# A change to a kernel

A Trainium2 kernel in raw Bass. Each change is traced through the code before it is run; then its result is given, and at the end why.

## The inputs

The reference program's inputs, by name, type and shape:

~~~text
L0_attn_x: float32 [2, 2048, 512]
L0_attn_Wq: float32 [512, 2048]
L0_attn_Wk: float32 [512, 2048]
L0_attn_Wv: float32 [512, 2048]
L0_attn_Wa: float32 [512, 16]
L0_attn_ba: float32 [16]
L0_attn_Wb: float32 [512, 16]
L0_attn_bb: float32 [16]
L0_attn_Wg: float32 [512, 2048]
L0_attn_Wo: float32 [2048, 512]
L0_attn_qcw: float32 [2048, 4]
L0_attn_qcb: float32 [2048]
L0_attn_kcw: float32 [2048, 4]
L0_attn_kcb: float32 [2048]
L0_attn_vcw: float32 [2048, 4]
L0_attn_vcb: float32 [2048]
L0_attn_ln_w: float32 [128]
L0_attn_ln_b: float32 [128]
L0_ffn_topk_idx: int32 [2, 256, 4]
L0_ffn_topk_weight: float32 [2, 256, 4]
L0_ffn_gate_weight: float32 [16, 352, 512]
L0_ffn_up_weight: float32 [16, 352, 512]
L0_ffn_down_weight: float32 [16, 512, 352]
~~~

## The kernel

This version passes the check below. Parts that the changes do not touch are left out, as marked.

~~~python
from contextlib import ExitStack
import concourse.bass as bass
import concourse.mybir as mybir
F32 = mybir.dt.float32
F32R = mybir.dt.float32r
I32 = mybir.dt.int32
ALU = mybir.AluOpType
ACT = mybir.ActivationFunctionType
P = 128
B, T, HID = 2, 2048, 512
H, D = 16, 128
KS = 4
NT = B * T
KC = HID // P
C = 128
G = 4
GT = G * C
GROUPS = T // GT
NG = NT // GT
NH = B * H
E, I, TOPK = 16, 352, 4
# ... lines 22 to 24 left out
SB = 16
TB = 32
NB = P // SB
STEPS = 38
UNROLL = 3
CHAIN = {1: 0, 6: 1, 8: 2, 11: 3, 15: 4, 18: 5, 19: 6, 22: 7, 23: 8, 26: 9, 30: 10, 36: 11}
PIECES = [len(range(-(-48 * i // STEPS), -(-48 * (i + 1) // STEPS))) for i in range(STEPS)]
PJ_OF = [[0, 1, 2, 0], [1, 2, 0, 1], [2, 0, 1, 2], [0, 1, 2, 1]]
# ... lines 33 to 43 left out
PLACE_AT = {30: (0, 1), 7: (2, 3)}
TN_PLACE_AT = 6
# ... lines 46 to 51 stand in the diff
def wait(eng, sem, value):
    if isinstance(value, int) and value <= 0:
        return
    eng.wait_ge(sem, value)
def fixed(eng, value, most):
    return value if isinstance(value, int) else eng.snap(eng.to_reg(value), max_val=most)
def loop(eng, n, turn):
    turn(0)
    with eng.Fori(1, n) as i:
        turn(i)
def program(nc, x, Wq, Wk, Wv, Wab, bab, Wg, Wo, taps, ln_w, ln_b, topk_idx, topk_weight, gate_up, down, out):
# ... lines 63 to 70 stand in the diff
        scale_d = nc.dram_tensor("scale_d", (NG, H, GT), F32, kind="Internal").ap()
        oT_d = nc.dram_tensor("oT_d", (NH, P, T), F32, kind="Internal").ap()
        base_d = nc.dram_tensor("base_d", (P // SB, 2, SB, G * SB), F32, kind="Internal").ap()
        x_rows = x.rearrange("b t n -> (b t) n")
        out_rows = out.rearrange("b t n -> (b t) n")
        ident = sb("ident", [P, 2, P])
        pow_half = sb("pow_half", [P, G])
        moe = sb("moe", [P, GT // P, HID])
        bank = [ctx.enter_context(nc.psum_tensor(f"bank{i}", [P, 512], F32)) for i in range(8)]
        x0 = (sb("x0_hi", [P, KC, GT], F32R), sb("x0_lo", [P, KC, GT], F32R))
# ... lines 81 to 92 stand in the diff
    TT = GT // P
    with ExitStack() as ctx:
        def sb(name, shape, dt=F32):
            return ctx.enter_context(nc.sbuf_tensor(name, shape, dt))
        def sem(name):
            return ctx.enter_context(nc.semaphore(name))
        x_hi, x_lo = x0
        w_hi, w_lo = w_cut
# ... lines 101 to 133 left out
        x_loaded = sem("x_loaded")
# ... lines 135 to 138 left out
        xn_done = sem("xn_done")
# ... lines 140 to 163 left out
        h_done = sem("h_done")
        h_hi_done = sem("h_hi_done")
# ... lines 166 to 171 stand in the diff
        END = E // 2 - 1
        def parts(g):
            return (x_hi, x_lo) if isinstance(g, int) and g == 0 else (xT_hi, xT_lo)
        block = ctx.enter_context(nc.Block())
        @block.sync
        def _(sp):
            def load_x(g):
                sp.dma_start(x_in[:], x_rows[bass.ds(g * GT, GT), :].rearrange("(i p) n -> p i n", p=P))\
                  .then_inc(x_loaded, 16)
            def load_expert(i):
                e = fixed(sp, i & (E - 1), E - 1)
                wait(sp, gu_lo_done, i)
                sp.dma_start(gu_raw[:], gate_up[bass.ds(e, 1)].rearrange("o (k p) n -> p (o k) n", p=P))\
                  .then_inc(gu_loaded, 16)
                wait(sp, dn_lo_done, i)
                sp.dma_start(dn_raw[:, 0:2], down[bass.ds(e, 1), 0:2 * P].rearrange("o (k p) n -> p (o k) n", p=P))\
                  .then_inc(dn_loaded, 16)
                sp.dma_start(dn_raw[0:I - 2 * P, 2], down[bass.ds(e, 1), 2 * P:I].rearrange("o p n -> (o p) n"))\
                  .then_inc(dn_loaded, 16)
            def store(g):
                hi, lo = parts(g)
                wait(sp, hi_done, g * TT + TT)
                sp.dma_start(xT_hi_d[bass.ds(g, 1)].rearrange("o p k t -> (o p) k t"), hi[:].bitcast(F32))\
                  .then_inc(xT_stored, 16)
                wait(sp, ab_done, g + 1)
                wait(sp, lo_done, g * TT + TT)
                sp.dma_start(xT_lo_d[bass.ds(g, 1)].rearrange("o p k t -> (o p) k t"), lo[:].bitcast(F32))\
                  .then_inc(xT_stored, 16)
                for part, dst in enumerate(gates_d[0:2]):
                    sp.dma_start(dst[bass.ds(g, 1)].rearrange("o h t -> (o h) t"), ab[part * H:(part + 1) * H, :])\
                      .then_inc(ab_stored, 16)
                wait(sp, gam_done, (g + 1) * G)
                sp.dma_start(gates_d[2][bass.ds(g, 1)].rearrange("o h t -> (o h) t"), gam[:].rearrange("h c t -> h (c t)"))\
                  .then_inc(ab_stored, 16)
# ... lines 206 to 211 stand in the diff
            wait(sp, dn_cleared, 1)
            load_expert(0)
# ... lines 214 to 224 stand in the diff
                load_expert(2 * j + 2)
                store(j)
            wait(sp, xn_done, END * TT)
            load_expert(2 * END + 1)
            load_x(END)
# ... lines 230 to 235 stand in the diff
            pool.memset(ident[:], 0.0).then_inc(const_built, 1)
            pool.memset(pow_half[:], -0.5).then_inc(const_built, 1)
            wait(pool, const_built, 2)
            for c in range(2):
                pool.affine_select(out=ident[:, c], in_=ident[:, c], compare_op=ALU.not_equal, fill=1.0, base=0,
# ... lines 241 to 243 left out
            def cut_low(e, q):
                wait(pool, dn_hi_done, e + 1)
                pool.tensor_tensor(dn_lo[:, q], dn_raw[:], dn_hi[:, q].bitcast(F32), ALU.subtract)\
                    .then_inc(dn_lo_done, 1)
            def deviation(g):
                wait(pool, veps_done, 2 * g + 2)
                pool.tensor_tensor(rstd[:], veps[:], pow_half[:], ALU.pow).then_inc(rstd_done, 1)
            def low(g, tiles):
                hi, lo = parts(g)
                for i in tiles:
# ... lines 254 to 257 left out
                    pool.tensor_tensor(lo[:, :, cols], xT[:, :, cols], hi[:, :, cols].bitcast(F32),
                                       ALU.subtract).then_inc(lo_done, 1)
# ... lines 260 to 266 stand in the diff
                        n = IC[m][1]
# ... lines 268 to 273 stand in the diff
                        cut_low(e + 1, 1 - q)
                    if group and q == 0:
# ... lines 276 to 283 stand in the diff
                pool.tensor_tensor(w_lo[:, i], w_raw[:, i], w_hi[:, i].bitcast(F32), ALU.subtract).then_inc(w_lo_done, 1)
            turn(END, final=True)
        @block.vector
        def _(dve):
            def statistics(g):
                last = TT - 1
                for i in range(TT):
                    if i == 0:
                        wait(dve, x_loaded, g * 16 + 16)
# ... lines 293 to 335 left out
            def cut_low(e, q):
                wait(dve, gu_hi_done, e + 1)
                dve.tensor_tensor(gu_lo[:, q], gu_raw[:], gu_hi[:, q].bitcast(F32), ALU.subtract)\
                   .then_inc(gu_lo_done, 1)
            cut_low(0, 0)
            gammas(0)
            def turn(j, group=True, final=False):
                for q in range(2):
                    e = 2 * j + q
                    for m in range(NM):
                        n = IC[m][1]
                        wait(dve, gated_done, NM * e + m + 1)
                        wait(dve, h_lo_done, NM * e)
                        dve.tensor_tensor(h[0:n, m], gated[0:n, m % 2], bank[2 * (m % 2) + 1][0:n, :], ALU.mult)\
                           .then_inc(h_done, 1)
                    if not (final and q == 1):
                        cut_low(e + 1, 1 - q)
                    if group and q == 0:
                        statistics(j)
                    if final and q == 1:
                        gammas(j)
                    for t in range(TT):
                        wait(dve, down_done, TT * e + t + 1)
                        wait(dve, moe_done, TT * e + 1)
                        dve.scalar_tensor_tensor(out=moe[:, t], in0=DOWN[t][:], scalar=route[:, t, bass.ds(e, 1)],
                                                 in1=moe[:, t], op0=ALU.mult, op1=ALU.add).then_inc(moe_done, 1)
                    if group and q == 0:
                        normalise(j)
                    if group and q == 1 and not final:
                        gammas(j)
# ... lines 366 to 370 left out
        def _(act):
            def cut_high(e, q):
                wait(act, gu_loaded, 16 * e + 16)
                act.activation(gu_hi[:, q], gu_raw[:], ACT.Copy).then_inc(gu_hi_done, 1)
                wait(act, dn_loaded, 32 * e + 32)
                act.activation(dn_hi[:, q], dn_raw[:], ACT.Copy).then_inc(dn_hi_done, 1)
            def take(g, tiles):
                for i in tiles:
# ... lines 379 to 386 left out
                    act.activation(parts(g)[0][:, :, cols], tile, ACT.Copy).then_inc(hi_done, 1)
            def gates(g):
                wait(act, z_done, g + 1)
                wait(act, ab_stored, g * 64)
                act.activation(ab[:], PREP[0][0:2 * H, :], ACT.Sigmoid, bias=bab_s[:, 0:1]).then_inc(ab_done, 1)
            take(0, range(TT))
# ... lines 393 to 399 stand in the diff
                        n = IC[m][1]
                        wait(act, gu_done, NM * e + m + 1)
                        wait(act, h_done, NM * e + max(m - 1, 0))
                        act.activation(gated[0:n, m % 2], bank[2 * (m % 2)][0:n, :], ACT.Silu).then_inc(gated_done, 1)
# ... lines 404 to 417 stand in the diff
                act.activation(w_hi[:, i], w_raw[:, i], ACT.Copy).then_inc(w_hi_done, 1)
            turn(END, final=True)
        @block.tensor
        def _(pe):
            def turn_tiles(g, tiles):
                for i in tiles:
                    wait(pe, xn_done, g * TT + i + 1)
# ... lines 425 to 440 left out
            def turn(j, group=True, final=False):
                for q in range(2):
# ... lines 443 to 445 left out
                    for m in range(NM):
# ... lines 447 to 450 left out
                        for u in range(2):
                            dst = bank[2 * (m % 2) + u][0:n, :]
# ... lines 453 to 466 left out
                    for m in range(NM):
# ... lines 468 to 472 left out
                        for t in range(TT):
                            dst, rows = DOWN[t][:], slice(t * P, (t + 1) * P)
# ... lines 475 to 480 left out
                    if group and q == 1 and not final:
                        gates(j)
            turn(0, group=False)
# ... lines 484 to 490 stand in the diff
        def sb(name, shape, dt=F32):
            return ctx.enter_context(nc.sbuf_tensor(name, shape, dt))
        def sem(name):
            return ctx.enter_context(nc.semaphore(name))
# ... lines 495 to 497 left out
        sel = sb("sel", [P, G, SB])
# ... lines 499 to 506 stand in the diff
        conv = [sb(f"conv{i}", [P, GT + KS - 1]) for i in range(3)]
# ... lines 508 to 530 left out
        TT = sb("TT", [P, 3, G, C])
# ... lines 532 to 543 left out
        oT = sb("oT", [P, GT])
        oG = sb("oG", [P, GT])
        PJ, WL, WH, TR, CO = bank[0:3], bank[3], bank[4], bank[5], bank[6:8]
# ... lines 547 to 549 left out
        x_loaded = [sem(f"hx_loaded{g}") for g in range(GROUPS)]
        w_loaded = [sem(f"w_loaded{i}") for i in range(NPROJ)]
        tap_loaded = sem("tap_loaded")
        alpha_loaded = [sem(f"alpha_loaded{i}") for i in range(2)]
        beta_loaded = [sem(f"beta_loaded{i}") for i in range(2)]
# ... lines 555 to 560 stand in the diff
        mid_done = sem("mid_done")
# ... lines 562 to 568 left out
        silu_done = sem("silu_done")
        tanh_done = sem("tanh_done")
# ... lines 571 to 585 left out
        wlo_done = sem("wlo_done")
# ... lines 587 to 598 left out
        conv_done = sem("conv_done")
# ... lines 600 to 613 left out
        def turns(eng, turn):
# ... lines 615 to 617 left out
            turn(eng, -1, 3, 11, False, True, True, True, True, False)
            for g in range(GROUPS):
                turn(eng, 0, g, g, True, True, True, True, True, g > 0)
            with nc.Fori(1, NH - 1, UNROLL, engines=bass.OrderedEngineSet([eng.engine]), hint_back_edge=True) as h3:
                for j in range(UNROLL):
# ... lines 623 to 630 stand in the diff
            return at
# ... lines 632 to 637 left out
        def cut_head(hh, g):
# ... lines 639 to 645 stand in the diff
        def _(sp):
            def load_x(b, g):
                group = b * GROUPS + g
                sp.dma_start(x_hi[g][:].bitcast(F32), xT_hi_d[group]).then_inc(x_loaded[g], 16)
                sp.dma_start(x_lo[g][:].bitcast(F32), xT_lo_d[group]).then_inc(x_loaded[g], 16)
            def load_w(i, h):
                sp.dma_start(w_raw[:, i], weights[i][:, bass.ds(h * D, D)].rearrange("(k p) n -> p k n", p=P))\
                  .then_inc(w_loaded[i], 16)
# ... lines 654 to 675 left out
            def spread(hh, g, d):
                at = counter(hh, g)
                for half in range(2):
                    if half == 0:
                        sp.wait_ge(lc_done, at(1, d + 1))
                    sp.dma_start(base_d[:, half], Lc[:].rearrange("p c t -> p (c t)")).then_inc(base_stored, 16)
                sp.wait_ge(base_stored, at(32, d + 1))
# ... lines 683 to 689 stand in the diff
                if not (isinstance(hh, int) and after[0] >= NH):
                    wait(sp, s_done, at(4, 0, 1))
                    load_gamma(*after)
# ... lines 693 to 700 stand in the diff
                    sp.wait_ge(decay_done, at(1, 5))
# ... lines 702 to 708 stand in the diff
                        sp.wait_ge(wlo_done, hh * NPROJ + (i + 1))
# ... lines 710 to 715 stand in the diff
                    sp.dma_start(oT_d[bass.ds(where, 1), :, gw * GT:(gw + 1) * GT].rearrange("o p t -> (o p) t"), oG[:])\
                      .then_inc(o_stored, 16)
# ... lines 718 to 721 left out
            sp.dma_start(lnw[:], ln_w).then_inc(ln_loaded, 16)
            sp.dma_start(lnb[:], ln_b).then_inc(ln_loaded, 16)
# ... lines 724 to 745 left out
            for g in range(GROUPS):
                turn(H - 2, g, x_next={1: 0, 2: 1, 3: 2}.get(g))
            for g in range(GROUPS):
                turn(H - 1, g, x_next={0: 3}.get(g))
            batch[0] = 1
            with sp.Fori(H, NH - 2) as hh:
# ... lines 752 to 762 stand in the diff
            n = 0
# ... lines 764 to 766 left out
            pool.memset(oT[:, 0:P], 0.0).then_inc(built, 1)
            pool.memset(q_gamma[:, 0, 0:1], 0.0).then_inc(x_loaded[0], 32)
# ... lines 769 to 771 left out
            part = oT[:, 0:P].rearrange("p (q r) -> p q r", r=TB)[:, :, 0:SB]
            pool.memset(part, 1.0).then_inc(built, 1)
            n += 1
            blocks = same[:].rearrange("p (q r) -> p q r", r=SB)
# ... lines 776 to 789 left out
            def cut_low(i, value):
# ... lines 791 to 797 stand in the diff
                    if s in SOLVE_AT and (proj if s > STEPS // 2 else inv):
# ... lines 799 to 837 left out
                    if ln and s == OG_AT:
                        pool.wait_ge(oT_done, at(1, 0))
                        wait(pool, o_stored, at(16, -1))
                        pool.wait_ge(gate_done, at(1, 0))
                        pool.tensor_tensor(oG[:], oT[:], gT[:, (n - 1) % 6], ALU.mult).then_inc(oG_done, 1)
# ... lines 843 to 848 stand in the diff
            dve.memset(S[:], 0.0).then_inc(s_done, 1)
            for c in range(G):
                dve.tensor_reduce(sel[:, c], ident[:, 0].rearrange("p (q i) -> p i q", i=SB), mybir.AxisListType.X,
                                  ALU.add).then_inc(sel_built, 1)
# ... lines 853 to 855 left out
            dve.tensor_reduce(same_c[:], same[:].rearrange("p (q t) -> p t q", t=TB), mybir.AxisListType.X, ALU.add)\
               .then_inc(compact_built, 1)
# ... lines 858 to 864 stand in the diff
                    if late and s == AT_AT:
# ... lines 866 to 870 left out
                    if g == 0 and s == 0 and proj and not (isinstance(hh, int) and hh < 0):
# ... lines 872 to 877 stand in the diff
                        for c in range(G):
                            dve.bn_stats(stats[:, c], o[:, (g - 1) % 2, c]).then_inc(stats_done, 1)
                    if ln and s == K_AT:
                        dve.wait_ge(stats_done, at(4, 0))
                    if late and s == K_AT:
# ... lines 883 to 966 left out
        def _(act):
            def cut_high(i, loads):
                act.wait_ge(w_loaded[i], loads)
# ... lines 970 to 976 stand in the diff
                w32 = WH[:, GT // 2:GT // 2 + GT // 8].rearrange("p (c t) -> p c t", c=G // 2)
                for s in range(STEPS):
                    if s == VSILU_AT and inv:
                        act.wait_ge(conv_done, at(9, 4))
                        wait(act, v_turned, at(1, 1))
                        act.activation(vT[:, n % 3], conv[2][:, 0:GT], ACT.Silu, bias=tap[:, 2, KS:KS + 1])\
                           .then_inc(silu_done, 1)
                        act.wait_ge(proj_done, at(NPROJ, 4))
# ... lines 985 to 1070 left out
                    if proj and s == QSILU_AT:
# ... lines 1072 to 1074 left out
                        act.activation(qT[:, (n + 4) % 3], conv[1][:, 0:GT], ACT.Silu, bias=tap[:, 1, KS:KS + 1])\
                           .then_inc(silu_done, 1)
                    if ln and s == OT_AT:
                        act.wait_ge(o_turned, at(1, 0))
                        wait(act, oG_done, at(1, -1))
                        act.activation(oT[:], TR[:], ACT.Identity, bias=lnb[:, 0:1], scale=lnw[:, 0:1])\
                           .then_inc(oT_done, 1)
                    if (g, s) in CUT_AT and cut_head(hh, g) is not None:
                        i = CUT_AT[g, s]
# ... lines 1084 to 1093 stand in the diff
                def bank_waits(i):
                    back, user = PJ_FREED[g][i]
                    if user == 3:
                        wait(pe, tanh_done, at(1, 5 - back))
                    else:
                        wait(pe, conv_done, at(9, 4 - back, 3 * user + 3))
                def project_some(pieces):
                    for _ in range(pieces):
                        i, j = divmod(sent[0], 3 * KC)
                        k, part = divmod(j, 3)
                        sent[0] += 1
                        dst = PJ[PJ_OF[g][i]][:]
                        if j == 0:
                            bank_waits(i)
                            if i == 0 and not (isinstance(hh, int) and hh < 0 and g == 0):
                                pe.wait_ge(x_loaded[g], (((hh + 1) >> 4) + 1) * 32)
                            if not (isinstance(hh, int) and hh < 0):
# ... lines 1111 to 1116 stand in the diff
                    if v == 0 and inv:
                        pe.wait_ge(tn_done, at(2, 3, 1))
                        if late:
                            pe.wait_ge(at_done, at(1, 2))
                    if v == 0 and mid:
# ... lines 1122 to 1170 left out
                def chain_step(k):
                    c, r = divmod(k, 3)
                    w = CO[c % 2]
                    first, final = g == 0 and c == 0, g == 3 and c == 3
# ... lines 1175 to 1204 left out
                for s in range(STEPS):
                    if late and s == A_AT:
                        pe.wait_ge(silu_done, at(3, 1, 2))
# ... lines 1208 to 1212 left out
                        last.then_inc(a_done, 1)
                    if s in VISIT_AT:
# ... lines 1215 to 1224 stand in the diff
                        if inv:
                            pe.wait_ge(lt_done, at(1, 4))
                        wait(pe, oT_done, at(1, -1))
                        for c in range(G - 1 if g == 2 else G):
                            last = pe.transpose(TR[:, chunk(c)], kT[:, (n + 1) % 6, chunk(c)], ident[:, 0])
                        last.then_inc(k_turned, 1)
                    if late and s == VT_AT:
                        pe.wait_ge(silu_done, at(3, 2))
# ... lines 1233 to 1246 left out
                    if ln and s == ON_TURN_AT:
# ... lines 1248 to 1250 left out
                        elif late:
                            pe.wait_ge(v_done, at(1, 2))
                        wait(pe, oT_done, at(1, -1))
                        for c in range(G):
# ... lines 1255 to 1278 stand in the diff
        o_lo_done = sem("o_lo_done")
        tile_done = sem("tile_done")
        x_moe_done = sem("x_moe_done")
# ... lines 1282 to 1333 stand in the diff
        @block.vector
        def _(dve):
# ... lines 1336 to 1342 stand in the diff
                if isinstance(j, int) and j < MOE_PAIRS:
                    dve.tensor_tensor(x_t[:, q], x_t[:, q], moe[:, 2 * j + q], ALU.add).then_inc(x_moe_done, 1)
                    wait(dve, x_moe_done, 2 * j + q + 1)
                wait(dve, tile_done, 2 * j + q + 1)
                wait(dve, y_stored[q], 16 * j)
                dve.tensor_tensor(y[:, q], bank[q][:], x_t[:, q], ALU.add).then_inc(y_done, 1)
            def turn(j, last=False):
                cut(j, 1)
                finish(j, 0)
                if not last:
# ... lines 1353 to 1362 stand in the diff
                turn(j)
            turn(PAIRS - 1, last=True)
        @block.tensor
        def _(pe):
            def turn(j):
                for q in range(2):
                    wait(pe, o_hi_done, 2 * j + q + 1)
# ... lines 1370 to 1380 stand in the diff
    import numpy as np
    import concourse.bacc as bacc
    from concourse import mybir as _mybir
    from concourse.bass_utils import run_bass_kernel_spmd
    a = {n.removeprefix("L0_"): np.asarray(v) for n, v in inputs.items()}
# ... lines 1386 to 1408 left out
~~~

## The check

Each version is built for the chip and then run in the instruction-level simulator with its race detector on. The run must end, and the outputs must be finite and agree with the reference within bounds. A version can fail by a data race, a semaphore race, a deadlock, NaN or inf, wrong values, a read of memory that it has not written, or a refusal by the build. The simulator fills memory that was never written with NaN and refuses most reads of bytes that still belong to an earlier tile. The race detector takes semaphore waits and drains, with what follows from them, as order. Queue order serves between TensorE's matmuls and transposes, except in the row-tile case below; on another engine it does not order a compute instruction's write after an earlier compute instruction's read, whatever the distance. It also counts as data races, when nothing orders them, two engines on one PSUM bank and 32-partition quadrant, reads included; two matmuls from different row tiles of one tiling mode into one bank and quadrant; and two Pool instructions in which different Q7 cores both read or both write the same 16 partitions, the cores being counted from each operand's start partition. A wait on an engine's compute instruction covers its earlier compute instructions. Most reads of SBUF or PSUM bytes last written under another tensor's name are refused, padding included.

## Change 1, to the kernel above

~~~diff
--- before.py
+++ after.py
@@ -46,6 +46,9 @@
 MT32_AT, TT64_AT, MT64_AT, TT128_AT = 21, 4, 27, 6
 O_AT = {16: 0, 28: 1, 29: 2, 1: 3}
 TAP_AT = {14: 0, 17: 1, 28: 2}
+TILES, TILE0 = 4, 4
+TILE_CUT_AT = {12: (0, 1), 22: (1, 1), 31: (2, 1), 4: (3, 0)}
+TILE_AT = 2
 CUT_AT = {(3, 20): 0, (3, 23): 1, (3, 36): 2, (0, 18): 3}
 SOLVE_PER = 2 * (SB - 1)
 BUILT = 12
@@ -63,8 +66,8 @@
     with ExitStack() as ctx:
         def sb(name, shape, dt=F32):
             return ctx.enter_context(nc.sbuf_tensor(name, shape, dt))
-        xT_hi_d = nc.dram_tensor("xT_hi_d", (NG, P, KC, GT), F32, kind="Internal").ap()
-        xT_lo_d = nc.dram_tensor("xT_lo_d", (NG, P, KC, GT), F32, kind="Internal").ap()
+        xT_hi_d = nc.dram_tensor("xT_hi_d", (NG + GROUPS, P, KC, GT), F32, kind="Internal").ap()
+        xT_lo_d = nc.dram_tensor("xT_lo_d", (NG + GROUPS, P, KC, GT), F32, kind="Internal").ap()
         alpha_d = nc.dram_tensor("alpha_d", (NG, H, GT), F32, kind="Internal").ap()
         beta_d = nc.dram_tensor("beta_d", (NG, H, GT), F32, kind="Internal").ap()
         gamma_d = nc.dram_tensor("gamma_d", (NG, H, G * (1 + C)), F32, kind="Internal").ap()
@@ -81,12 +84,16 @@
         w_raw = sb("w_raw", [P, 4, KC, D])
         w_cut = (sb("w_hi", [P, 4, KC, D], F32R), sb("w_lo", [P, 4, KC, D], F32R))
         weights = (Wk, Wq, Wv, Wg)
-        inputs = (x_rows, Wab, bab, topk_idx, topk_weight, gate_up, down)
+        wo_rows = Wo.rearrange("(r k p) n -> r p k n", p=P, k=KC)
+        inputs = (x_rows, wo_rows, Wab, bab, topk_idx, topk_weight, gate_up, down)
         prepare(nc, bank, ident, pow_half, moe, x0, w_raw, w_cut, weights, inputs, (xT_hi_d, xT_lo_d), (alpha_d, beta_d, gamma_d, scale_d))
-        heads(nc, bank, ident, pow_half, xT_hi_d, xT_lo_d, (alpha_d, beta_d, gamma_d, scale_d), base_d, oT_d, x0, w_raw, w_cut, weights, taps, ln_w, ln_b)
-        project(nc, bank, moe, x_rows, oT_d, Wo, out_rows)
+        x_hi = [x0[0]] + [sb(f"hx_hi{g}", [P, KC, GT], F32R) for g in range(1, GROUPS)]
+        x_lo = [x0[1]] + [sb(f"hx_lo{g}", [P, KC, GT], F32R) for g in range(1, GROUPS)]
+        heads(nc, bank, ident, pow_half, xT_hi_d, xT_lo_d, (alpha_d, beta_d, gamma_d, scale_d), base_d, oT_d, x_hi, x_lo, w_raw, w_cut, weights, taps, ln_w, ln_b,
+              x_rows, out_rows)
+        project(nc, bank, moe, x_rows, oT_d, x_hi, x_lo, w_raw, w_cut, out_rows)
 def prepare(nc, bank, ident, pow_half, moe, x0, w_raw, w_cut, weights, inputs, xT_d, gates_d):
-    x_rows, Wab, bab, topk_idx, topk_weight, gate_up, down = inputs
+    x_rows, wo_rows, Wab, bab, topk_idx, topk_weight, gate_up, down = inputs
     xT_hi_d, xT_lo_d = xT_d
     DOWN, PREP = (bank[4], bank[5], bank[2], bank[3]), bank[6:8]
     NM = len(IC)
@@ -166,6 +173,10 @@
         h_lo_done = sem("h_lo_done")
         down_done = sem("down_done")
         moe_done = sem("moe_done")
+        wo_loaded = sem("wo_loaded")
+        wo_hi_done = sem("wo_hi_done")
+        wo_lo_done = sem("wo_lo_done")
+        wo_stored = sem("wo_stored")
         w_loaded = sem("pw_loaded")
         w_hi_done = sem("pw_hi_done")
         w_lo_done = sem("pw_lo_done")
@@ -206,6 +217,13 @@
                 wait(sp, scale_done, g + 1)
                 sp.dma_start(gates_d[3][bass.ds(g, 1)].rearrange("o h t -> (o h) t"), scale[:].rearrange("h c t -> h (c t)"))\
                   .then_inc(ab_stored, 16)
+            def load_wo(r):
+                wait(sp, wo_lo_done, 4 * r)
+                sp.dma_start(w_raw[:].rearrange("p k c d -> p k (c d)"), wo_rows[r]).then_inc(wo_loaded, 16)
+            def store_wo(r):
+                for part, done, dst in ((w_hi, wo_hi_done, xT_hi_d), (w_lo, wo_lo_done, xT_lo_d)):
+                    wait(sp, done, 4 * r + 4)
+                    sp.dma_start(dst[NG + r], part[:].bitcast(F32).rearrange("p k c d -> p k (c d)")).then_inc(wo_stored, 16)
             load_x(0)
             sp.dma_start(wab[:], Wab.rearrange("(k p) n -> p k n", p=P)).then_inc(small_loaded, 16)
             sp.dma_start(bab_s[:], bab).then_inc(small_loaded, 16)
@@ -214,11 +232,24 @@
             sp.dma_start(idx[:], topk_idx.rearrange("(t p) k -> p t k", p=P)).then_inc(top_loaded, 16)
             sp.dma_start(top_w[:], topk_weight.rearrange("(t p) k -> p t k", p=P)).then_inc(top_loaded, 16)
             store(0)
+            load_wo(0)
             load_expert(1)
             load_expert(2)
+            store_wo(0)
+            load_wo(1)
+            wait(sp, xn_done, TT)
+            load_expert(3)
+            load_x(1)
+            store_wo(1)
+            load_wo(2)
+            load_expert(4)
+            store(1)
+            store_wo(2)
+            load_wo(3)
+            store_wo(3)
             for i in range(4):
                 sp.dma_start(w_raw[:, i], weights[i][:, 0:D].rearrange("(k p) n -> p k n", p=P)).then_inc(w_loaded, 16)
-            with sp.Fori(1, END) as j:
+            with sp.Fori(2, END) as j:
                 wait(sp, xn_done, j * TT)
                 load_expert(2 * j + 1)
                 load_x(j)
@@ -230,6 +261,7 @@
             store(END)
             wait(sp, xT_stored, NG * 32)
             wait(sp, ab_stored, NG * 64)
+            wait(sp, wo_stored, GROUPS * 32)
         @block.gpsimd
         def _(pool):
             pool.memset(dn_raw[:, 2], 0.0).then_inc(dn_cleared, 1)
@@ -260,7 +292,13 @@
             deviation(0)
             low(0, range(TT))
             cut_low(0, 0)
-            def turn(j, group=True, final=False):
+            def wo_low(r, blocks):
+                for i in blocks:
+                    wait(pool, wo_stored, 32 * r)
+                    wait(pool, wo_hi_done, 4 * r + i + 1)
+                    pool.tensor_tensor(w_lo[:, i], w_raw[:, i], w_hi[:, i].bitcast(F32), ALU.subtract)\
+                        .then_inc(wo_lo_done, 1)
+            def turn(j, group=True, final=False, wo=False):
                 for q in range(2):
                     e = 2 * j + q
                     for m in range(NM):
@@ -268,6 +306,8 @@
                         wait(pool, h_hi_done, NM * e + m + 1)
                         pool.tensor_tensor(h_lo[0:n, m], h[0:n, m], h_hi[0:n, m].bitcast(F32), ALU.subtract)\
                             .then_inc(h_lo_done, 1)
+                        if wo:
+                            wo_low(e, ((0,), (1,), (2, 3))[m])
                         if final and q == 1 and m < 2:
                             low(j, (2 * m, 2 * m + 1))
                     if not (final and q == 1):
@@ -276,8 +316,9 @@
                         deviation(j)
                     if group and q == 1 and not final:
                         low(j, range(TT))
-            turn(0, group=False)
-            with pool.Fori(1, END) as j:
+            turn(0, group=False, wo=True)
+            turn(1, wo=True)
+            with pool.Fori(2, END) as j:
                 turn(j)
             wait(pool, w_hi_done, 4)
             for i in range(4):
@@ -393,7 +434,12 @@
             cut_high(0, 0)
             wait(act, small_loaded, 32)
             gates(0)
-            def turn(j, group=True, final=False):
+            def wo_high(r, blocks):
+                for i in blocks:
+                    wait(act, wo_stored, 32 * r)
+                    wait(act, wo_loaded, 16 * r + 16)
+                    act.activation(w_hi[:, i], w_raw[:, i], ACT.Copy).then_inc(wo_hi_done, 1)
+            def turn(j, group=True, final=False, wo=False):
                 for q in range(2):
                     e = 2 * j + q
                     for m in range(NM):
@@ -404,14 +450,17 @@
                         wait(act, h_done, NM * e + m + 1)
                         wait(act, down_done, TT * e)
                         act.activation(h_hi[0:n, m], h[0:n, m], ACT.Copy).then_inc(h_hi_done, 1)
+                        if wo:
+                            wo_high(e, ((0,), (1,), (2, 3))[m])
                         if group and q == 1 and m < 2:
                             take(j, (2 * m, 2 * m + 1))
                     if not (final and q == 1):
                         cut_high(e + 1, 1 - q)
                     if group and q == 1:
                         gates(j)
-            turn(0, group=False)
-            with act.Fori(1, END) as j:
+            turn(0, group=False, wo=True)
+            turn(1, wo=True)
+            with act.Fori(2, END) as j:
                 turn(j)
             wait(act, w_loaded, 64)
             for i in range(4):
@@ -484,7 +533,8 @@
             with pe.Fori(1, END) as j:
                 turn(j)
             turn(END, final=True)
-def heads(nc, bank, ident, pow_half, xT_hi_d, xT_lo_d, gates_d, base_d, oT_d, x0, w_raw, w_cut, weights, taps, ln_w, ln_b):
+def heads(nc, bank, ident, pow_half, xT_hi_d, xT_lo_d, gates_d, base_d, oT_d, x_hi, x_lo, w_raw, w_cut, weights, taps, ln_w, ln_b,
+          x_rows, out_rows):
     NPROJ = len(weights)
     alpha_d, beta_d, gamma_d, scale_d = gates_d
     with ExitStack() as ctx:
@@ -499,8 +549,6 @@
         none = sb("none", [P, KS - 1])
         lnw = sb("lnw", [P, 1])
         lnb = sb("lnb", [P, 1])
-        x_hi = [x0[0]] + [sb(f"hx_hi{g}", [P, KC, GT], F32R) for g in range(1, GROUPS)]
-        x_lo = [x0[1]] + [sb(f"hx_lo{g}", [P, KC, GT], F32R) for g in range(1, GROUPS)]
         w_hi, w_lo = w_cut
         tap_next = sb("tap_next", [P, 3, KS + 1])
         tap = sb("tap", [P, 3, KS + 1])
@@ -555,6 +603,10 @@
         gamma_loaded = [sem(f"gamma_loaded{i}") for i in range(2)]
         scale_loaded = [sem(f"scale_loaded{i}") for i in range(2)]
         o_stored = sem("o_stored")
+        xt_loaded = sem("xt_loaded")
+        y_done = sem("hy_done")
+        y_stored = sem("hy_stored")
+        quarter_loaded = sem("quarter_loaded")
         proj_done = sem("proj_done")
         a_done = sem("a_done")
         step_done = sem("step_done")
@@ -623,8 +675,8 @@
                     for g in range(GROUPS):
                         turn(eng, h3 + j, g, (4 + 4 * j + g) % 12, True, True, True, True, True, True)
             for g in range(GROUPS):
-                turn(eng, NH - 1, g, 4 + g, True, g < 3, g < 2, g < 1, False, True)
-            turn(eng, NH, 0, 8, False, False, False, False, False, True)
+                turn(eng, NH - 1, g, 4 + g, True, g < 3, g < 2, g < 1, False, True, tile=g)
+            turn(eng, NH, 0, 8, False, False, False, False, False, True, tile=TILES)
         def counter(hh, g):
             def at(per, d, c=0):
                 return hh * (GROUPS * per) + ((g + d) * per + c)
@@ -639,7 +691,7 @@
             ahead = hh + (2 if g == 3 else 1)
             if not isinstance(ahead, int):
                 return ahead
-            return ahead if 1 <= ahead < NH else None
+            return ahead if 1 <= ahead <= NH else None
         def row_loads(hh, g):
             return (hh * (GROUPS // 2)) * 16 + (g // 2 + 1) * 16
         @block.sync
@@ -683,7 +735,22 @@
                 row = SB * G * SB
                 sp.dma_start(Lb[:].rearrange("p i c t -> p (i c t)"),
                              bass.AP(base_d.tensor, 0, [[row, P // 8], [0, 8], [1, row]])).then_inc(base_loaded, 16)
-            def turn(hh, g, x_next=None, after_next=True):
+            oT = oT_d.rearrange("(b h) p t -> b p h t", b=B)
+            def load_quarter(i, j, done):
+                sp.dma_start(w_raw[:, i], oT[0, :, KC * i:KC * i + KC, j * P:(j + 1) * P]).then_inc(done, 16)
+            def load_tile(j):
+                for i in range(NPROJ):
+                    sp.wait_ge(wlo_done, (NH + j - 2) * NPROJ + i + 1)
+                    if j < TILES:
+                        load_quarter(i, TILE0 + j, w_loaded[i])
+                    else:
+                        load_quarter(i, 0, quarter_loaded)
+            def load_xt(j):
+                sp.dma_start(conv[j % 3][:, 0:GT], x_rows[(TILE0 + j) * P:(TILE0 + j + 1) * P, :]).then_inc(xt_loaded, 16)
+            def store_y(j):
+                sp.wait_ge(y_done, j + 1)
+                sp.dma_start(out_rows[(TILE0 + j) * P:(TILE0 + j + 1) * P, :], conv[j % 3][:, 0:GT]).then_inc(y_stored, 16)
+            def turn(hh, g, x_next=None, b_next=1, after_next=True, tile=None):
                 at = counter(hh, g)
                 after = (hh, g + 1) if g < 3 else (hh + 1, 0)
                 later = (hh + 1, g + 2) if g < 2 else (hh + 2, g - 2)
@@ -693,8 +760,8 @@
                     wait(sp, r_done, at(4, 0))
                     load_scale(*after)
                 if x_next is not None:
-                    sp.wait_ge(proj_done, NPROJ * ((H - 1) * GROUPS + x_next + 1))
-                    load_x(1, x_next)
+                    sp.wait_ge(proj_done, NPROJ * ((b_next * H - 1) * GROUPS + x_next + 1))
+                    load_x(b_next, x_next)
                 if not (isinstance(hh, int) and later[0] >= NH):
                     sp.wait_ge(diag_b_done, at(1, 5))
                     load_beta(*later)
@@ -702,7 +769,10 @@
                     load_alpha(*later)
                 if not (isinstance(hh, int) and hh == NH - 1):
                     spread(hh, g, 4)
-                if g == 1 and after_next:
+                if isinstance(hh, int) and hh == NH - 2 and g == 1:
+                    sp.wait_ge(o_stored, 16 * H * GROUPS)
+                    load_tile(0)
+                elif g == 1 and after_next:
                     h2 = (hh + 2) & (H - 1)
                     h2 = fixed(sp, h2, H - 1)
                     for i in range(NPROJ):
@@ -710,6 +780,17 @@
                         load_w(i, h2)
                     sp.wait_ge(tap_copied, hh + 2)
                     load_tap(h2)
+                if tile is not None:
+                    if tile == 0:
+                        sp.wait_ge(silu_done, NH * GROUPS * 3)
+                        for j in range(3):
+                            load_xt(j)
+                    else:
+                        store_y(tile - 1)
+                    load_tile(tile + 1)
+                    if tile == 2:
+                        sp.wait_ge(y_stored, 16)
+                        load_xt(3)
                 if not (isinstance(hh, int) and hh == 0 and g == 0):
                     sp.wait_ge(oG_done, at(1, 0))
                     where, gw = (hh, g - 1) if g > 0 else (hh - 1, 3)
@@ -752,11 +833,14 @@
                 for g in range(GROUPS):
                     turn(hh, g)
             for g in range(GROUPS):
-                turn(NH - 2, g)
+                turn(NH - 2, g, x_next={1: 0, 2: 1, 3: 2}.get(g), b_next=2)
             for g in range(GROUPS):
-                turn(NH - 1, g, after_next=False)
+                turn(NH - 1, g, x_next={0: 3}.get(g), b_next=2, after_next=False, tile=g)
+            store_y(TILES - 1)
             sp.wait_ge(oG_done, NH * GROUPS)
             sp.dma_start(oT_d[NH - 1, :, 3 * GT:4 * GT], oG[:]).then_inc(o_stored, 16)
+            sp.wait_ge(quarter_loaded, 16 * NPROJ)
+            sp.wait_ge(y_stored, 16 * TILES)
             sp.wait_ge(o_stored, 16 * NH * GROUPS)
         @block.gpsimd
         def _(pool):
@@ -791,7 +875,7 @@
                 pool.wait_ge(whi_done, value)
                 pool.tensor_tensor(w_lo[:, i], w_raw[:, i], w_hi[:, i].bitcast(F32), ALU.subtract).then_inc(wlo_done, 1)
             pool.wait_ge(compact_built, 2)
-            def turn(pool, hh, g, n, chain, late, mid, inv, proj, ln):
+            def turn(pool, hh, g, n, chain, late, mid, inv, proj, ln, tile=None):
                 at = counter(hh, g)
                 par, cur = (g + 1) % 2, g % 2
                 for s in range(STEPS):
@@ -843,6 +927,10 @@
                     if (g, s) in CUT_AT and cut_head(hh, g) is not None:
                         i = CUT_AT[g, s]
                         cut_low(i, (cut_head(hh, g) - 1) * NPROJ + (i + 1))
+                    if tile is not None and s in TILE_CUT_AT:
+                        i, j = TILE_CUT_AT[s][0], tile + TILE_CUT_AT[s][1]
+                        if 0 < j < TILES:
+                            cut_low(i, (NH + j - 1) * NPROJ + (i + 1))
             turns(pool, turn)
         @block.vector
         def _(dve):
@@ -858,7 +946,7 @@
             dve.tensor_reduce(mask_c[:], oT[:, 0:P].rearrange("p (q t) -> p t q", t=TB), mybir.AxisListType.X, ALU.add)\
                .then_inc(compact_built, 1)
             dve.wait_ge(compact_built, 2)
-            def turn(dve, hh, g, n, chain, late, mid, inv, proj, ln):
+            def turn(dve, hh, g, n, chain, late, mid, inv, proj, ln, tile=None):
                 at = counter(hh, g)
                 par, cur = (g + 1) % 2, g % 2
                 for s in range(STEPS):
@@ -872,6 +960,11 @@
                         dve.wait_ge(tap_loaded, (hh + 2) * 16)
                         dve.wait_ge(silu_done, at(3, 4))
                         dve.tensor_copy(tap[:], tap_next[:]).then_inc(tap_copied, 1)
+                    if tile and s == TILE_AT:
+                        dve.wait_ge(proj_done, (NH * GROUPS + tile) * NPROJ)
+                        dve.wait_ge(xt_loaded, 16 * (3 if tile < 4 else 4))
+                        y = conv[(tile - 1) % 3][:, 0:GT]
+                        dve.tensor_tensor(y, PJ[(tile - 1) % 3][:], y, ALU.add).then_inc(y_done, 1)
                     if ln and s == BN_AT:
                         dve.wait_ge(o_copied, at(4, 0))
                         wait(dve, on_done, at(4, -1))
@@ -970,7 +1063,7 @@
                 act.activation(w_hi[:, i], w_raw[:, i], ACT.Copy).then_inc(whi_done, 1)
             act.wait_ge(built, BUILT)
             act.wait_ge(ln_loaded, 32)
-            def turn(act, hh, g, n, chain, late, mid, inv, proj, ln):
+            def turn(act, hh, g, n, chain, late, mid, inv, proj, ln, tile=None):
                 at = counter(hh, g)
                 par, cur = (g + 1) % 2, g % 2
                 w64 = WH[:, 0:GT // 4].rearrange("p (c t) -> p c t", c=G // 2)
@@ -1084,10 +1177,15 @@
                         h = cut_head(hh, g)
                         act.wait_ge(proj_done, (h - 1) * (GROUPS * NPROJ) + (3 * NPROJ + i + 1))
                         cut_high(i, h * 16)
+                    if tile is not None and s in TILE_CUT_AT:
+                        i, j = TILE_CUT_AT[s][0], tile + TILE_CUT_AT[s][1]
+                        if 0 < j < TILES:
+                            act.wait_ge(proj_done, (NH * GROUPS + j - 1) * NPROJ + i + 1)
+                            cut_high(i, (NH + j) * 16)
             turns(act, turn)
         @block.tensor
         def _(pe):
-            def turn(pe, hh, g, n, chain, late, mid, inv, proj, ln):
+            def turn(pe, hh, g, n, chain, late, mid, inv, proj, ln, tile=None):
                 at = counter(hh, g)
                 par, cur = (g + 1) % 2, g % 2
                 sent = [0]
@@ -1111,6 +1209,24 @@
                                 pe.wait_ge(wlo_done, hh * NPROJ + (i + 1))
                         a, b = ((w_hi, x_hi[g]), (w_hi, x_lo[g]), (w_lo, x_hi[g]))[part]
                         last = pe.matmul(dst, a[:, i, k], b[:, k], start=(j == 0), stop=(j == 3 * KC - 1))
+                        if j == 3 * KC - 1:
+                            last.then_inc(proj_done, 1)
+                def out_some(pieces):
+                    for _ in range(pieces):
+                        i, j = divmod(sent[0], 3 * KC)
+                        k, part = divmod(j, 3)
+                        sent[0] += 1
+                        if j == 0:
+                            if i == 0:
+                                wait(pe, y_done, tile - 2)
+                                pe.wait_ge(conv_done, (NH * GROUPS - 1) * 9 + (9 if tile else 3))
+                                if tile:
+                                    pe.wait_ge(tanh_done, NH * GROUPS)
+                            pe.wait_ge(x_loaded[i], (B + 1) * 32)
+                            pe.wait_ge(wlo_done, (NH + tile - 1) * NPROJ + (i + 1))
+                        a, b = ((w_hi, x_hi[i]), (w_hi, x_lo[i]), (w_lo, x_hi[i]))[part]
+                        last = pe.matmul(PJ[tile % 3][:], a[:, i, k], b[:, k], start=(i == 0 and j == 0),
+                                         stop=(i == NPROJ - 1 and j == 3 * KC - 1))
                         if j == 3 * KC - 1:
                             last.then_inc(proj_done, 1)
                 def visit_waits(v):
@@ -1215,10 +1331,14 @@
                         visit_waits(VISIT_AT[s])
                     if proj:
                         project_some(1)
+                    if tile is not None and tile < TILES:
+                        out_some(1)
                     if s in VISIT_AT:
                         visit(VISIT_AT[s])
                     if proj:
                         project_some(PIECES[s] - 1)
+                    if tile is not None and tile < TILES:
+                        out_some(PIECES[s] - 1)
                     if chain and s in CHAIN:
                         chain_step(CHAIN[s])
                     if late and s == KT_AT:
@@ -1255,24 +1375,20 @@
                             last = pe.transpose(TR[:, chunk(c)], on[:, c], ident[:, 0])
                         last.then_inc(o_turned, 1)
             turns(pe, turn)
-def project(nc, bank, moe, x_rows, oT_d, Wo, out_rows):
-    HQ = 4
+def project(nc, bank, moe, x_rows, oT_d, wo_hi, wo_lo, w_raw, w_cut, out_rows):
+    DONE = TILES // 2
     with ExitStack() as ctx:
         def sb(name, shape, dt=F32):
             return ctx.enter_context(nc.sbuf_tensor(name, shape, dt))
         def sem(name):
             return ctx.enter_context(nc.semaphore(name))
-        wo_raw = sb("wo_raw", [P, H, HID])
-        wo_hi = sb("wo_hi", [P, H, HID], F32R)
-        wo_lo = sb("wo_lo", [P, H, HID], F32R)
-        o_raw = sb("o_raw", [P, 2, H, P])
-        o_hi = sb("o_hi", [P, 2, H, P], F32R)
-        o_lo = sb("o_lo", [P, 2, H, P], F32R)
+        def tile_of_heads(tile):
+            return tile[:].rearrange("p i k d -> p (i k) d")
+        o_raw = [tile_of_heads(w_raw), sb("o_raw", [P, H, P])[:]]
+        o_hi = [tile_of_heads(w_cut[0]), sb("o_hi", [P, H, P], F32R)[:]]
+        o_lo = [tile_of_heads(w_cut[1]), sb("o_lo", [P, H, P], F32R)[:]]
         x_t = sb("x_t", [P, 2, HID])
         y = sb("y", [P, 2, HID])
-        wo_loaded = [sem(f"wo_loaded{k}") for k in range(H // HQ)]
-        wo_hi_done = sem("wo_hi_done")
-        wo_lo_done = sem("wo_lo_done")
         o_loaded = [sem(f"o_loaded{q}") for q in range(2)]
         x_loaded = [sem(f"xr_loaded{q}") for q in range(2)]
         o_hi_done = sem("o_hi_done")
@@ -1282,52 +1398,47 @@
         y_done = sem("y_done")
         y_stored = [sem(f"y_stored{q}") for q in range(2)]
         oT = oT_d.rearrange("(b h) p t -> b p h t", b=B)
-        PAIRS = NT // P // 2
+        PAIRS = NT // P // 2 - DONE
         MOE_PAIRS = GT // P // 2
         block = ctx.enter_context(nc.Block())
         @block.sync
         def _(sp):
             def load_o(b, i, q):
-                sp.dma_start(o_raw[:, q], oT[bass.ds(b, 1), :, :, bass.ds(i * (2 * P) + q * P, P)]
+                sp.dma_start(o_raw[q], oT[bass.ds(b, 1), :, :, bass.ds(i * (2 * P) + q * P, P)]
                              .rearrange("o p h t -> (o p) h t")).then_inc(o_loaded[q], 16)
-            load_o(0, 0, 0)
-            wo_rows = Wo.rearrange("(h p) n -> p h n", p=P)
-            for k in range(H // HQ):
-                sp.dma_start(wo_raw[:, k * HQ:(k + 1) * HQ], wo_rows[:, k * HQ:(k + 1) * HQ]).then_inc(wo_loaded[k], 16)
-            def turn(b, i, begun=False):
-                j = b * (PAIRS // B) + i
+            def turn(j, b, i, begun=False):
                 for q in range(2):
                     if not (begun and q == 0):
                         wait(sp, o_lo_done, 2 * j + q - 1)
                         load_o(b, i, q)
                     wait(sp, y_done, 2 * j + q - 1)
-                    sp.dma_start(x_t[:, q], x_rows[bass.ds(j * (2 * P) + q * P, P), :]).then_inc(x_loaded[q], 16)
-            turn(0, 0, begun=True)
-            with sp.Fori(1, PAIRS // B) as i:
-                turn(0, i)
-            with sp.Fori(0, PAIRS // B) as i:
-                turn(1, i)
+                    sp.dma_start(x_t[:, q], x_rows[bass.ds(b * T + i * (2 * P) + q * P, P), :]).then_inc(x_loaded[q], 16)
+            turn(0, 0, 0, begun=True)
+            turn(1, 0, 1)
+            with sp.Fori(MOE_PAIRS, T // P // 2 - DONE) as j:
+                turn(j, 0, j + DONE)
+            with sp.Fori(T // P // 2 - DONE, PAIRS) as j:
+                turn(j, 1, j - (T // P // 2 - DONE))
         @block.gpsimd
         def _(pool):
-            def turn(j):
+            def turn(j, i):
                 for q in range(2):
                     wait(pool, y_done, 2 * j + q + 1)
-                    pool.dma_start(out_rows[bass.ds(j * (2 * P) + q * P, P), :], y[:, q]).then_inc(y_stored[q], 16)
-            loop(pool, PAIRS, turn)
+                    pool.dma_start(out_rows[bass.ds(i * (2 * P) + q * P, P), :], y[:, q]).then_inc(y_stored[q], 16)
+            for j in range(MOE_PAIRS):
+                turn(j, j)
+            with pool.Fori(MOE_PAIRS, PAIRS) as j:
+                turn(j, j + DONE)
             for q in range(2):
                 wait(pool, y_stored[q], 16 * PAIRS)
         @block.scalar
         def _(act):
-            wait(act, o_loaded[0], 16)
-            act.activation(o_hi[:, 0], o_raw[:, 0], ACT.Copy).then_inc(o_hi_done, 1)
-            for i in range(0, H, HQ):
-                act.wait_ge(wo_loaded[i // HQ], 16)
-                act.activation(wo_hi[:, i:i + HQ], wo_raw[:, i:i + HQ], ACT.Copy).then_inc(wo_hi_done, 1)
+            act.activation(o_hi[0], o_raw[0], ACT.Copy).then_inc(o_hi_done, 1)
             def turn(j, skip=0):
                 for q in range(skip, 2):
-                    wait(act, o_loaded[q], 16 * j + 16)
+                    wait(act, o_loaded[q], 16 * j + 16 * q)
                     wait(act, tile_done, 2 * j + q - 1)
-                    act.activation(o_hi[:, q], o_raw[:, q], ACT.Copy).then_inc(o_hi_done, 1)
+                    act.activation(o_hi[q], o_raw[q], ACT.Copy).then_inc(o_hi_done, 1)
             turn(0, skip=1)
             with act.Fori(1, PAIRS) as j:
                 turn(j)
@@ -1336,7 +1447,7 @@
             def cut(j, q):
                 wait(dve, o_hi_done, 2 * j + q + 1)
                 wait(dve, tile_done, 2 * j + q - 1)
-                dve.tensor_tensor(o_lo[:, q], o_raw[:, q], o_hi[:, q].bitcast(F32), ALU.subtract)\
+                dve.tensor_tensor(o_lo[q], o_raw[q], o_hi[q].bitcast(F32), ALU.subtract)\
                    .then_inc(o_lo_done, 1)
             def finish(j, q):
                 wait(dve, x_loaded[q], 16 * j + 16)
@@ -1353,10 +1464,6 @@
                     cut(j + 1, 0)
                 finish(j, 1)
             cut(0, 0)
-            for i in range(0, H, HQ):
-                wait(dve, wo_hi_done, i // HQ + 1)
-                dve.tensor_tensor(wo_lo[:, i:i + HQ], wo_raw[:, i:i + HQ], wo_hi[:, i:i + HQ].bitcast(F32),
-                                  ALU.subtract).then_inc(wo_lo_done, 1)
             for j in range(MOE_PAIRS):
                 turn(j)
             with dve.Fori(MOE_PAIRS, PAIRS - 1) as j:
@@ -1370,11 +1477,10 @@
                     wait(pe, o_lo_done, 2 * j + q + 1)
                     wait(pe, y_done, 2 * j + q - 1)
                     for i in range(H):
-                        if isinstance(j, int) and j == 0 and q == 0 and i % HQ == 0:
-                            pe.wait_ge(wo_lo_done, i // HQ + 1)
-                        pe.matmul(bank[q][:], o_hi[:, q, i], wo_hi[:, i], start=(i == 0), stop=False)
-                        pe.matmul(bank[q][:], o_hi[:, q, i], wo_lo[:, i], start=False, stop=False)
-                        last = pe.matmul(bank[q][:], o_lo[:, q, i], wo_hi[:, i], start=False, stop=(i == H - 1))
+                        r, k = divmod(i, KC)
+                        pe.matmul(bank[q][:], o_hi[q][:, i], wo_hi[r][:, k], start=(i == 0), stop=False)
+                        pe.matmul(bank[q][:], o_hi[q][:, i], wo_lo[r][:, k], start=False, stop=False)
+                        last = pe.matmul(bank[q][:], o_lo[q][:, i], wo_hi[r][:, k], start=False, stop=(i == H - 1))
                     last.then_inc(tile_done, 1)
             loop(pe, PAIRS, turn)
 def kernel(**inputs):
~~~

### Trace

1. Hunks in order.
- Constants TILES=4, TILE0=4, TILE_CUT_AT and TILE_AT are added.
- xT_hi_d and xT_lo_d grow from NG to NG+GROUPS entries (8 to 12) in DRAM.
- program builds wo_rows and allocates x_hi and x_lo for the whole program. It passes x_hi, x_lo, w_raw and w_cut on to project.
- prepare gains wo_loaded, wo_hi_done, wo_lo_done and wo_stored. SP gains load_wo and store_wo and peels turn 1. Pool gains wo_low, and Act gains wo_high inside turns 0 and 1.
- heads gains xt_loaded, y_done, y_stored and quarter_loaded. turns gets tile=, and cut_head now admits NH.
- SP in heads gets load_quarter, load_tile, load_xt and store_y, called from turn. x_next now has b_next.
- Pool and Act in heads cut tiles. DVE adds PJ to conv. PE gets out_some into PJ[tile % 3].
- project drops its Wo buffers, aliases parity 0 of o_raw, o_hi and o_lo to w_raw and w_cut, skips two pairs and renumbers its loops.

2. Shapes of the Wo path. `wo_rows = Wo.rearrange("(r k p) n -> r p k n", p=P, k=KC)`: Wo has H*D = 2048 rows, so r=4 and wo_rows[r] is [128, 4, 512]. The destination `w_raw[:].rearrange("p k c d -> p k (c d)")` is [128, 4, 4*128] = [128, 4, 512]. store_wo writes `dst[NG + r]`, also [128, 4, 512], at indices 8 to 11 of 12. These shapes agree.

3. Does the Wo pipeline in prepare make progress? SP order after store(0): load_wo(0), load_expert(1), load_expert(2), store_wo(0), load_wo(1), wait xn_done 4, load_expert(3), load_x(1), store_wo(1), load_wo(2), load_expert(4), store(1), store_wo(2), load_wo(3), store_wo(3).
- Act at e=0 runs wo_high(0): wo_loaded 16, from load_wo(0). Satisfied.
- load_expert(2) waits for gu_lo_done 2 and dn_lo_done 2. These come from the cuts of expert 1 after the m loop of e=0, whose Wo blocks need only load_wo(0). No cycle.
- Act at e=1 runs wo_high(1): wo_stored 32 and wo_loaded 32. SP reaches store_wo(0) and load_wo(1) before load_expert(3). Fine.
- Act at e=2 runs wo_high(2): wo_stored 64 and wo_loaded 48. store_wo(1) and load_wo(2) precede load_expert(4). Fine.

4. e=3 (j=1, q=1) on Act needs the same question. At m=0 the code runs `wo_high(e, ((0,), (1,), (2, 3))[m])` and only afterwards `take(j, (2 * m, 2 * m + 1))`. wo_high(3) waits for wo_stored 96 and wo_loaded 64. Two stores of 16 per r make 32 each, so 96 needs store_wo(2) complete, and 64 needs load_wo(3). On SP both stand behind store(1), whose first wait is `wait(sp, hi_done, g * TT + TT)` = 8. hi_done reaches 4 from take(0, range(TT)), and counts 5 to 8 come only from take(1, ...), which Act runs after wo_high(3, (0,)). SP therefore waits on Act and Act on SP. The printed lines give no other increment of hi_done for group 1. This is a certain hang if the program is ever run.

5. Does building get that far? The new DMAs of heads are traced next. In SP: `oT = oT_d.rearrange("(b h) p t -> b p h t", b=B)`. oT_d is (NH, P, T) = (32, 128, 2048), so oT is [2, 128, 16, 2048] with dims b, p, h, t. The name shadows the SBUF oT only inside this function, and the printed SP lines use only oT_d and oG otherwise.

6. load_quarter: `sp.dma_start(w_raw[:, i], oT[0, KC * i:KC * i + KC, :, j * P:(j + 1) * P])`. For i=0, j=4 (TILE0 + 0) the index 0 drops b, the slice 0:4 falls on p, the full slice on h, and 512:640 on t. The source is [4, 16, 128], which is 8192 elements. The destination w_raw[:, 0] of [P, 4, KC, D] is [128, 4, 128], which is 65536 elements. For i=3 the source is p 12:16, again [4, 16, 128]. The heads KC*i to KC*i+3 would have to be selected on the third dim; project's own load, `oT[bass.ds(b, 1), :, :, ...]` with "o p h t", confirms the dim order. Neither the shapes nor the element counts match, so this copy cannot be formed.

7. Is the line reached while the kernel is built? turn(NH - 2, g) is called from a Python loop with an integer hh, and at g == 1 the branch `isinstance(hh, int) and hh == NH - 2 and g == 1` calls load_tile(0), hence load_quarter(0, 4, w_loaded[0]). It is emitted unconditionally. Instructions are created before anything runs, so the mismatch of step 6 is met before the hang of step 4.

8. Remaining places, briefly. Weight counts: load_tile(0) waits for wlo_done (NH-2)*4+i+1, head NH-1's last cut. Cutting tile 0 as head NH waits for w_loaded NH*16, and tile j for (NH+j)*16. These are consistent. load_tile(0)'s `o_stored` bound of 16*64 covers batch 0, and Pool allows one output store in flight before rewriting oG, so the bound is sound at head 30.

9. load_x(2, g) reads entry 8+g, and out_some waits for x_loaded (B+1)*32 = 96, matching three loads (the memset's increment of 32 stands in for group 0's first). The PSUM start flag is given once per tile in PJ[tile % 3], with 48 matmuls over 38 steps. DVE waits for proj_done (128+tile)*4, which is the last quarter of tile-1. xt_loaded 48 covers three loads and 64 the fourth.

10. project: o_loaded[0] needs 16*j because the first tile comes through quarter_loaded inside heads, and o_loaded[1] needs 16*j+16. Both match. Quarter 4 uses the same load_quarter, so it carries the same bad slice.

11. Weighing. Two faults are certain on the printed lines: the DMA of [4, 16, 128] into [128, 4, 128], and the cycle between store(1) and wo_high(3). The first is met while instructions are created, the second only on running. The Trainium skill does not say how the builder words such a refusal, but operands differing eightfold in element count leave little room for acceptance. The forecast is a refusal by the build, with a hang as the alternative should the builder let the copy through.

Verdict before the run: the build refuses it (chance of passing: 2 in 100).

### Result

The version deadlocked.

~~~text
DeadlockException: Deadlock detected!
simulate(): machine quiescent with 13 timeline(s) still parked — deadlock:
  Core 0: SP waits for ACT, ACT waits for SP.
  The program has branches, so an instruction said to be still to come may never run.
  Core 0: SP is stuck at I-108 (DMACopy, kernel.py:205): hi_done (Sem109) is 4 and must be >= 8. ACT I-953 (Activation, kernel.py:428) would add 1, but comes 5 instructions after I-946, where ACT is stuck; 11 more instructions would add to it.
  Core 0: ACT is stuck at I-946 (EventSemaphore, just before kernel.py:441): wo_stored (Sem140) is 64 and must be >= 96. SP I-119 (DMACopy, kernel.py:226) would add 16, but comes 7 instructions after I-108, where SP is stuck; 3 more instructions would add to it.
  Core 0: PL is stuck at I-333 (EventSemaphore, just before kernel.py:299): wo_stored (Sem140) is 64 and must be >= 96. SP I-119 (DMACopy, kernel.py:226) would add 16, but comes 7 instructions after I-108, where SP is stuck; 3 more instructions would add to it.
  Core 0: DVE is stuck at I-683 (EventSemaphore, just before kernel.py:390): gated_done (Sem131) is 10 and must be >= 11. ACT I-959 (Activation, kernel.py:449) would add 1, but com
~~~

## Trying a fix

Step 4 found this: SP in store(1) needs hi_done 8 and has 4; ACT, likewise PL, needs wo_stored 96 and has 64. The message is cut in DVE's line. The repair moves store_wo(2) and load_wo(3) before store(1), leaving Act's steps alone.

~~~diff
--- before.py
+++ after.py
@@ -48,5 +48,5 @@
 TAP_AT = {14: 0, 17: 1, 28: 2}
 TILES, TILE0 = 4, 4
-TILE_CUT_AT = {12: (0, 1), 22: (1, 1), 31: (2, 1), 4: (3, 0)}
+TILE_CUT_AT = {20: (0, 1), 22: (1, 1), 31: (2, 1), 4: (3, 0)}
 TILE_AT = 2
 CUT_AT = {(3, 20): 0, (3, 23): 1, (3, 36): 2, (0, 18): 3}
@@ -244,7 +244,7 @@
             load_wo(2)
             load_expert(4)
-            store(1)
             store_wo(2)
             load_wo(3)
+            store(1)
             store_wo(3)
             for i in range(4):
@@ -464,4 +464,5 @@
                 turn(j)
             wait(act, w_loaded, 64)
+            wait(act, wo_stored, GROUPS * 32)
             for i in range(4):
                 act.activation(w_hi[:, i], w_raw[:, i], ACT.Copy).then_inc(w_hi_done, 1)
@@ -790,5 +791,5 @@
                     load_tile(tile + 1)
                     if tile == 2:
-                        sp.wait_ge(y_stored, 16)
+                        sp.wait_ge(y_stored, 32)
                         load_xt(3)
                 if not (isinstance(hh, int) and hh == 0 and g == 0):
~~~

store_wo(2) needs only cuts of e=2, so wo_stored reaches 96. A hidden slip is mended: tile 1's first cut at step 12 preceded tile 0's last at 18, upsetting wlo_done 128 and 129, so it moves to 20. As a precaution 32 replaces 16 for y_stored, which two output stores share, and Act awaits wo_stored 128 before rewriting w_hi. Left-out waits in heads, and whether its silu precedes step 20, remain the risk. Chance of passing: 71 in 100.

The patched version passed the check.

The pass, in the simulator and not on a chip, confirms that nothing hangs in `prepare` or `heads`. Moving `store_wo(2)` and `load_wo(3)` cures the cycle; `store(1)` now stands behind them in SP's queue. The other three hunks were not tested alone. By the printed code the cut order was wrong at step 12, while the wait for 32 and Act's wait for 128 may add order not needed. That the silu precedes step 20 rested on left-out lines.

## Why change 1 failed

Each engine's stream stops at an unmet wait, so a wait closes a circle when its increment stands, in another queue, behind an entry that needs work placed after the wait. Before the change nothing ahead of `take` waited for Wo, so `store(1)` was always served. The Trainium skill's "DMA: Bandwidth & Descriptors" puts the wait on the issuing sequencer, and "Debugging Trainium Hangs" names unsatisfiable waits as a cause, so a chip would hang too (not run).

The trace in hindsight. Step 4 found this cycle with the right numbers, though it did not mention Pool. Step 6 went wrong: it quoted `oT[0, KC * i:KC * i + KC, :, j * P:(j + 1) * P]`, which is not in the diff. The printed line is `oT[0, :, KC * i:KC * i + KC, j * P:(j + 1) * P]`. After index 0 drops b, the full slice falls on p and 0:4 on h, giving [128, 4, 128], the shape of `w_raw[:, i]`.

Step 7 built an unconditional refusal on that, step 10 repeated it as the "bad slice", and step 11 ranked it above the hang. The version was built and simulated, and the patched version keeps that load unchanged.

Step 3's waits hold. Step 8's products hold too, but it called them consistent without the order of the steps. In turn (NH-1, 0) Pool reached tile 1's cut of block 0 at step 12, before tile 0's cut of block 3 at 18. The former would raise `wlo_done` to 128, the count that `load_tile(1)` and `out_some` take as proof of the latter. Pool there also waited for `whi_done` 129, which Act gives at step 18. No run reached this.

To carry over. When a change adds waits before work that another queue's earlier entry needs, follow both queues in order until each wait has its increment. Before a shape mismatch outranks such a cycle, check the quoted slice character by character against the diff. Where one semaphore counts several cuts, list them in step order as well as by number.
